# A change to a kernel

A Trainium2 kernel in raw Bass. Each change is traced through the code before it is run; then its result is given, and at the end why.

## The inputs

From the reference program:

~~~python
kernel_name = 'mk_cond_seq_d2_seqx_r4_63f1ce'
~~~

The reference program's inputs, by name, type and shape:

~~~text
x: float32 [64, 64, 256]
cond_256: float32 [64, 64]
L0_cond_attn_gamma_w: float32 [256, 64]
L0_cond_attn_beta_w: float32 [256, 64]
L0_cond_W_q: float32 [256, 256]
L0_cond_W_k: float32 [256, 256]
L0_cond_W_v: float32 [256, 256]
L0_cond_W_o: float32 [256, 256]
L0_cond_attn_alpha_w: float32 [256, 64]
L0_cond_ffn_gamma_w: float32 [256, 64]
L0_cond_ffn_beta_w: float32 [256, 64]
L0_cond_gate_w: float32 [1024, 256]
L0_cond_hidden_w: float32 [1024, 256]
L0_cond_out_w: float32 [256, 1024]
L0_cond_out_b: float32 [256]
L0_cond_ffn_alpha_w: float32 [256, 64]
L1_cond_weight: float32 [256]
L1_cond_bias: float32 [256]
L1_cond_lin_w: float32 [256, 64]
L1_cond_lin_b: float32 [256]
~~~

## The kernel

This version passes the check below. Parts that the changes do not touch are left out, as marked.

~~~python
from contextlib import ExitStack
import numpy as np
import concourse.bass as bass
from concourse import mybir
F32, F32R, BF16, I32 = mybir.dt.float32, mybir.dt.float32r, mybir.dt.bfloat16, mybir.dt.int32
ALU, ACT, AX = mybir.AluOpType, mybir.ActivationFunctionType, mybir.AxisListType
P = 128
B, L, D = 64, 64, 256
HEADS, DH = 16, 16
DT = 64
HID = 4 * D
KD = D // P
SEQ = 8
TOK = SEQ * L
GROUPS = B // SEQ
TT = TOK // P
G = 2
J = 4
CH = HID // P
SCALE = (HEADS / D) ** 0.5
EPS_RMS, EPS_LN = 1e-6, 1e-5
NEWTON = 3
LD_TABLE = 16 * 3
LD_SHIFT = 16 * 5
SETUP_TANH, SETUP_SHIFT = 1, 5
ZEROED = 3
RSQRT_MAGIC = float(0x5F3759DF)
TABLES = ("attn_gamma", "attn_beta", "attn_alpha", "ffn_gamma", "ffn_beta", "ffn_alpha")
GA, BA, AA, GF, BF, AF = range(6)
C_ID, C_PAR, C_NEG, C_BLK, C_ONE, C_ROW, C_SEL = 0, 128, 130, 134, 166, 198, 202
C_END = C_SEL + G * SEQ * 2
# ... lines 32 to 45 left out
def build(nc, x, xT, condT, tabT, linT, linb, lnw, lnb, wqkT, wvT, woT, ghT, outT, outb_dram,
          consts, out):
    with ExitStack() as ctx:
        def sb(name, shape, dt=F32):
            return ctx.enter_context(nc.sbuf_tensor(name, shape, dt))
        def sem(name):
            return ctx.enter_context(nc.semaphore(name))
# ... lines 53 to 59 left out
        gh = sb("gh", [P, 2, KD, 2 * HID], F32R)
# ... lines 61 to 64 left out
        xtok = sb("xtok", [P, TT, D])
# ... lines 66 to 72 left out
        qpair = sb("qpair", [P, G, J, TOK])
# ... lines 74 to 83 left out
        x2s = sb("x2s", [P, 2, KD, TOK], F32R)
        act_t = sb("act_t", [P, 2, TOK])
        hs = sb("hs", [P, 2, 2, TOK], F32R)
        final = sb("final", [P, TT, D])
        shift = sb("shift", [P, TT, D])
        stat = sb("stat", [P, 2, TT, 6])
        mv = sb("mv", [P, 2, TT, 2])
        nt1 = sb("nt1", [P, 3, TT])
        nt3 = sb("nt3", [P, 3, TT])
        nt2 = sb("nt2", [P, 3, P])
        banks = ctx.enter_context(nc.psum_tensor("banks", [P, 8, 512], F32))
        shift_dram = nc.dram_tensor("shift_dram", [B, D], F32, kind="Internal").ap()
# ... lines 96 to 108 left out
        kpair_moved, qpair_moved, out_stored, shift_stored = map(
            sem, ("kpair_moved", "qpair_moved", "out_stored", "shift_stored"))
        zeroed, selectors_ready = sem("zeroed"), sem("selectors_ready")
# ... lines 112 to 114 left out
        k_mm, q_mm, v_mm, s_mm, mt_mm, st_mm, den_mm, o_mm, xt_mm, op_mm, ss_mm, rb_mm, gate_mm, hidden_mm, out_mm, ft_mm = map(
            sem, ("k_mm", "q_mm", "v_mm", "s_mm", "mt_mm", "st_mm", "den_mm", "o_mm", "xt_mm", "op_mm", "ss_mm",
                  "rb_mm", "gate_mm", "hidden_mm", "out_mm", "ft_mm"))
        k_ready, q_ready, v_ready, max_ready, negmax_ready, p_ready = map(
            sem, ("k_ready", "q_ready", "v_ready", "max_ready", "negmax_ready", "p_ready"))
        norm1_steps, xs_scaled, xn_gamma, xn_beta, xs_hi, xs_lo = map(
            sem, ("norm1_steps", "xs_scaled", "xn_gamma", "xn_beta", "xs_hi", "xs_lo"))
        o_steps, o_hi, o_lo, x2_steps, sq_ready, x2_gamma = map(
            sem, ("o_steps", "o_hi", "o_lo", "x2_steps", "sq_ready", "x2_gamma"))
        norm2_steps, x2n_steps, x2s_hi, x2s_lo = map(
            sem, ("norm2_steps", "x2n_steps", "x2s_hi", "x2s_lo"))
        tanh_ready, h_steps, h_hi, h_lo = map(sem, ("tanh_ready", "h_steps", "h_hi", "h_lo"))
        x2_kept, x3_steps, x3_tok, ln_steps, final_steps = map(
            sem, ("x2_kept", "x3_steps", "x3_tok", "ln_steps", "final_steps"))
        stage = (work_b, work_d)
        def ktiles(a):
            return a.rearrange("(k p) n -> p k n", p=P)
        chunks = [(ktiles(wqkT), wqk[:, 0], wqk[:, 1]), (ktiles(woT), wo[:, 0], wo[:, 1])]
        EARLY = len(chunks)
# ... lines 134 to 140 left out
        def stage_view(n):
            flat = stage[n % 2][:, :, :].rearrange("p a n -> p (a n)")
            shape = chunks[n][1].shape
            flat = flat[:, 0:int(np.prod(shape[1:]))]
            return flat if len(shape) == 2 else flat.rearrange("p (a n) -> p a n", a=shape[1])
        def cut_in_slot(c):
            return range(EARLY + 2 * (c - 3), EARLY + 2 * (c - 2)) if 3 <= c <= 5 else ()
        def later(g):
            return not isinstance(g, int) or g > 0
        def table(t, g, m=None):
            if m is not None:
                return tabs[:, t, m, bass.ds(g * SEQ, SEQ)].unsqueeze(2).to_broadcast([P, SEQ, L])
            return tabs[:, t, :, bass.ds(g * SEQ, SEQ)].unsqueeze(3).to_broadcast([P, KD, SEQ, L])
        def by_seq(ap):
            return ap.rearrange("p k (b t) -> p k b t", b=SEQ)
        def by_token(ap):
            return ap.rearrange("p (b t) -> p b t", b=SEQ)
# ... lines 158 to 160 left out
        shift_v = shift_dram.rearrange("(g c b) f -> g b c f", g=GROUPS, c=TT)
        passes = [(k, a, b) for a, b in ((0, 0), (1, 0), (0, 1)) for k in range(KD)]
        RS = 1 + 3 * NEWTON
        N1, N2, LN = 2 * TT + 2 + RS, 1 + RS, 2 * TT + 1 + RS
        X3, FS = 2 * KD, 2 * TT
        block = ctx.enter_context(nc.Block())
        @block.sync
        def _(sp):
            def load_stage(n):
                if n >= 2:
                    sp.wait_ge(stage_hi, n - 1)
                    sp.wait_ge(stage_lo, n - 1)
                sp.dma_start(stage_view(n), chunks[n][0]).then_inc(ld_stage[n % 2], 16)
            def load_x(g):
                if later(g):
                    sp.wait_ge(xt_mm, g)
                sp.dma_start(xtok[:, :, :], x_v[g]).then_inc(ld_x, 16)
            def load_res(g):
                if later(g):
                    sp.wait_ge(x2_steps, 2 * g)
                sp.dma_start(xres[:, :, :], xT_v[g]).then_inc(ld_res, 16)
# ... lines 182 to 187 left out
            def move_pairs(g):
                sp.wait_ge(k_ready, 3 * g + 1)
                for j in range(J):
                    r = slice(32 * j, 32 * j + 32)
                    sp.dma_start(kpair[r, :, j, :], kTb[r, :, :]).then_inc(kpair_moved, 16)
                sp.wait_ge(q_ready, 3 * g + 1)
                for j in range(J):
                    r = slice(32 * j, 32 * j + 32)
                    sp.dma_start(qpair[r, :, j, :], qT[r, :, :]).then_inc(qpair_moved, 16)
# ... lines 197 to 212 left out
            sp.dma_start(shift_dram, cvec[0:B]).then_inc(shift_stored, 16)
            sp.wait_ge(zeroed, ZEROED)
            move_pairs(0)
            load_stage(EARLY + 2)
            load_stage(EARLY + 3)
            load_x(1)
            load_res(0)
            sp.wait_ge(shift_stored, 16)
            for n in range(EARLY + 4, len(chunks)):
                load_stage(n)
            move_pairs(1)
            def step(i, first=False):
                load_x(i + 1)
                load_res(i)
# ... lines 227 to 246 left out
        def _(pe):
            mm = nc.tensor.matmul
            def setup_tables():
                pe.wait_ge(ld_tables, LD_TABLE)
                for t in range(len(TABLES)):
                    for k in range(KD):
                        c = (t * KD + k) * B
                        last = mm(banks[:, c // 512, c % 512:c % 512 + B], tabw[:, t, P * k:P * k + P], cond,
                                  start=True, stop=True)
                last.then_inc(tables_mm, 1)
            def setup_shift():
                pe.wait_ge(ld_lin, LD_SHIFT)
                mm(banks[0:B, 2, 0:D], cond, linw, start=True, stop=True).then_inc(shift_mm, 1)
            def transpose_x(g):
                pe.wait_ge(xs_scaled, g + 1)
                if later(g):
                    pe.wait_ge(p_ready, 4 * g)
                for k in range(KD):
                    for t in range(TT):
                        last = nc.tensor.transpose(banks[:, 4 + k, P * t:P * t + P],
                                                   xtok[:, t, P * k:P * k + P], ident)
                last.then_inc(xt_mm, 1)
# ... lines 269 to 277 left out
            def k_proj(g):
                pe.wait_ge(xs_hi, g + 1)
                project_qk(g, 1, k_mm)
# ... lines 281 to 283 left out
            def v_proj(g):
                if later(g):
                    pe.wait_ge(x2_steps, 2 * g)
                    pe.wait_ge(norm2_steps, N2 * (g - 1) + 1)
                for b in range(SEQ):
                    for k in range(KD):
                        for e in range(2):
                            wcols = wv[:, k, :].rearrange("p (j e d) -> p j e d", e=2, d=DH)[:, :, e, :]
                            last = mm(banks[64 * e:64 * e + 64, 6 + b // 4, P * (b % 4):P * (b % 4) + P],
                                      xn[:, k, L * b:L * b + L], wcols, start=(k == 0), stop=(k == KD - 1))
                last.then_inc(v_mm, 1)
            def scores_for_max(g, n):
# ... lines 296 to 302 left out
                for i in range(4):
                    b = 4 * (n % 2) + i
                    last = mm(banks[:, base + i // 2, 256 * (i % 2):256 * (i % 2) + 256], qpar[:, h, b],
                              kpair[:, h, :, L * b:L * b + L], start=True, stop=True)
                last.then_inc(s_mm, 1)
            def transpose_max(g):
                for e in range(2):
                    r = slice(64 * e, 64 * e + 64)
                    last = nc.tensor.transpose(max_t[r, :], smax[r, :], identb[r, :])
                last.then_inc(mt_mm, 1)
            def scores(g, n):
                h = n // 2
                if n == 0:
                    pe.wait_ge(negmax_ready, g + 1)
                    pe.wait_ge(qpair_moved, 64 * g + 64)
                else:
                    pe.wait_ge(p_ready, 4 * g + n)
                for i in range(4):
                    b = 4 * (n % 2) + i
                    dst = banks[:, 4 + i // 2, 256 * (i % 2):256 * (i % 2) + 256]
                    mm(dst, kpar[:, h, b], qpair[:, h, :, L * b:L * b + L], start=True, stop=False)
                    last = mm(dst, sel[:, SEQ * h + b], negmax[:, :, :], start=False, stop=True)
                last.then_inc(st_mm, 1)
            def attend(g, h):
                pe.wait_ge(p_ready, 4 * g + 2 * h + 2)
                if h:
                    pe.wait_ge(o_steps, 4 * g + 2)
                for j in range(J):
                    last = mm(banks[32 * j:32 * j + 32, 7, :], cst[:, C_BLK:C_BLK + 32], pt[:, :, j, :],
                              start=True, stop=True)
                last.then_inc(den_mm, 1)
                for b in range(SEQ):
                    for j in range(J):
                        last = mm(banks[32 * j:32 * j + 32, 6, L * b:L * b + L], vblk[:, b, J * h + j],
                                  pt[:, b, j, :], start=True, stop=True)
                last.then_inc(o_mm, 1)
# ... lines 339 to 346 left out
            def square_sums(g):
                pe.wait_ge(sq_ready, g + 1)
                for t in range(TT):
                    for k in range(KD):
                        last = mm(banks[32 * t:32 * t + 32, 7, 0:P], cst[:, C_ONE:C_ONE + 32],
                                  work_c[:, k, P * t:P * t + P], start=(k == 0), stop=(k == KD - 1))
                last.then_inc(ss_mm, 1)
            def spread_rms(g):
                pe.wait_ge(norm2_steps, N2 * g + N2)
                if later(g):
                    pe.wait_ge(x3_steps, X3 * g - KD)
                for t in range(TT):
                    last = mm(banks[:, 1, P * t:P * t + P], row[:, t, :], nt2[:, 1, :], start=True, stop=True)
                last.then_inc(rb_mm, 1)
            def gate_hidden(f, c, alternate=False):
                base, back = (2 + 2 * (c % 2), 2) if alternate else (2, 1)
                if c == 0:
                    pe.wait_ge(x2s_hi, KD * f + 1)
                    if later(f):
                        pe.wait_ge(x3_tok, f)
                elif c >= back:
                    pe.wait_ge(h_steps, 2 * CH * f + 2 * (c - back) + 1)
                for part, done in enumerate((gate_mm, hidden_mm)):
                    if c >= back and part:
                        pe.wait_ge(h_steps, 2 * CH * f + 2 * (c - back) + 2)
                    w = HID * part + P * c
                    for n, (k, a, b) in enumerate(passes):
                        if c == 0 and part == 0 and n == 1:
                            pe.wait_ge(x2s_hi, KD * f + KD)
                        if c == 0 and part == 0 and n >= 4:
                            pe.wait_ge(x2s_lo, KD * f + k + 1)
                        last = mm(banks[:, base + part, :], gh[:, a, k, w:w + P], x2s[:, b, k, :],
                                  start=(n == 0), stop=(n == 5))
                    last.then_inc(done, 1)
            def ffn_out(f, c):
                pe.wait_ge(h_hi, CH * f + c + 1)
                pe.wait_ge(h_lo, CH * f + c + 1)
                for m in range(KD):
                    for a, b in ((0, 0), (1, 0), (0, 1)):
                        last = mm(banks[:, m, :], wout[:, a, c, P * m:P * m + P], hs[:, c % 2, b, :],
                                  start=(c == 0 and a == b == 0), stop=(c == CH - 1 and b == 1))
                last.then_inc(out_mm, 1)
            def transpose_out(f):
                for k in range(KD):
                    pe.wait_ge(x3_steps, X3 * f + KD + k + 1)
                    for t in range(TT):
                        c = 256 * (t % 2) + P * k
                        last = nc.tensor.transpose(banks[:, 2 + t // 2, c:c + P],
                                                   work_d[:, k, P * t:P * t + P], ident)
                last.then_inc(ft_mm, 1)
            def head(g, norm2=True, ln=True):
                if norm2:
                    square_sums(g - 1)
                k_proj(g)
                if ln:
                    ffn_out(g - 2, CH - 1)
                v_proj(g)
                if norm2:
                    spread_rms(g - 1)
                if ln:
                    transpose_out(g - 2)
                q_proj(g)
            def main(g, fed=True, more=True):
                f = g - 1
                if fed:
                    gate_hidden(f, 0)
                scores_for_max(g, 0)
                scores_for_max(g, 1)
                if fed:
                    gate_hidden(f, 1)
                    ffn_out(f, 0)
                scores_for_max(g, 2)
                scores_for_max(g, 3)
                if fed:
                    gate_hidden(f, 2)
                pe.wait_ge(max_ready, 4 * g + 4)
                if fed:
                    ffn_out(f, 1)
                transpose_max(g)
                if fed:
                    gate_hidden(f, 3)
                scores(g, 0)
                if fed:
                    ffn_out(f, 2)
                    gate_hidden(f, 4)
                scores(g, 1)
                if fed:
                    ffn_out(f, 3)
                attend(g, 0)
                scores(g, 2)
                if fed:
                    gate_hidden(f, 5)
                scores(g, 3)
                if fed:
                    ffn_out(f, 4)
                attend(g, 1)
                if fed:
                    gate_hidden(f, 6)
                if more:
                    transpose_x(g + 1)
                if fed:
                    ffn_out(f, 5)
                o_proj(g)
                if fed:
                    gate_hidden(f, 7)
                    ffn_out(f, 6)
# ... lines 453 to 484 left out
        def _(act):
            def cut_hi(n):
                act.wait_ge(ld_stage[n % 2], 16 * (n // 2 + 1))
                nc.scalar.activation(chunks[n][1], stage_view(n), ACT.Copy).then_inc(stage_hi, 1)
            def xs_split(g):
                act.wait_ge(xn_beta, g + 1)
                nc.scalar.activation(xs[:, 0], xn[:, :, :], ACT.Copy).then_inc(xs_hi, 1)
# ... lines 492 to 502 left out
            def tanh(f, c, base=2):
                act.wait_ge(gate_mm, CH * f + c + 1)
                if c == 0 and later(f):
                    act.wait_ge(x3_steps, X3 * f)
                if c >= 2 or later(f):
                    act.wait_ge(h_lo, CH * f + c - 1)
                nc.scalar.activation(act_t[:, c % 2, :], banks[:, base, :], ACT.Tanh, scale=0.5)\
                    .then_inc(tanh_ready, 1)
            def hidden_hi(f, c):
                act.wait_ge(h_steps, 2 * CH * f + 2 * c + 2)
                if c >= 2 or later(f):
                    act.wait_ge(out_mm, CH * f + c - 1)
                nc.scalar.activation(hs[:, c % 2, 0, :], act_t[:, c % 2, :], ACT.Copy).then_inc(h_hi, 1)
            def exp(g, n):
                act.wait_ge(st_mm, 4 * g + n + 1)
                act.wait_ge(o_mm, 2 * g + n // 2)
                b = 4 * (n % 2)
                nc.scalar.activation(pt[:, b:b + 4].rearrange("p b j q -> p (b j q)"),
                                     banks[:, 4:6, :].rearrange("p k n -> p (k n)"), ACT.Exp,
                                     scale=SCALE).then_inc(p_ready, 1)
            def o_split(g, h):
                act.wait_ge(o_steps, 4 * g + 2 * h + 2)
                nc.scalar.activation(os_[:, 0, h, :], work_c[:, 1, :], ACT.Copy).then_inc(o_hi, 1)
            def square(g):
                act.wait_ge(x2_steps, 2 * g + 2)
                act.wait_ge(o_lo, 2 * g + 2)
                nc.scalar.activation(work_c[:, :, :], x2[:, :, :], ACT.Square).then_inc(sq_ready, 1)
            def x2_split(g):
# ... lines 531 to 533 left out
            def copy_x3(f):
                act.wait_ge(ft_mm, f + 1)
                if later(f):
                    act.wait_ge(out_stored, 16 * f)
                nc.scalar.activation(final[:, :, :].rearrange("p t n -> p (t n)"),
                                     banks[:, 2:4, :].rearrange("p k n -> p (k n)"), ACT.Copy)\
                    .then_inc(x3_tok, 1)
            def keep_x2(f):
                act.wait_ge(ft_mm, f)
                nc.scalar.activation(work_d[:, :, :], x2[:, :, :], ACT.Copy).then_inc(x2_kept, 1)
            def feed(f, c, base=2):
                tanh(f, c, base)
                hidden_hi(f, c)
            def head(g, norm2=True, ln=True):
                k_out(g)
                v_out(g)
                if ln:
                    copy_x3(g - 2)
                if norm2:
                    x2_split(g - 1)
                    keep_x2(g - 1)
            def main(g, fed=True, more=True):
                f = g - 1
                def fill(c):
                    if fed:
                        feed(f, c)
                    else:
                        for n in cut_in_slot(c):
                            cut_hi(n)
                for c in range(4):
                    fill(c)
                exp(g, 0)
                fill(4)
                exp(g, 1)
                exp(g, 2)
                o_split(g, 0)
                fill(5)
                exp(g, 3)
                o_split(g, 1)
                fill(6)
                if more:
                    xs_split(g + 1)
                if fed:
                    tanh(f, 7)
                square(g)
                if fed:
                    hidden_hi(f, 7)
            cut_hi(0)
            xs_split(0)
            cut_hi(1)
            act.wait_ge(setup_dve, SETUP_TANH)
            nc.scalar.activation(cvec[0:B], cvec[0:B], ACT.Tanh).then_inc(setup_act, 1)
            act.wait_ge(zeroed, ZEROED)
            head(0, norm2=False, ln=False)
            main(0, fed=False)
            head(1, ln=False)
            act.wait_ge(shift_stored, 16)
            main(1)
            head(2)
# ... lines 593 to 598 left out
            keep_x2(GROUPS - 1)
            for c in range(CH):
                feed(GROUPS - 1, c, 2 + 2 * (c % 2))
            copy_x3(GROUPS - 1)
        @block.vector
        def _(dve):
            V = nc.vector
            def rsqrt(steps, n, v, y, t):
                V.tensor_scalar(y.bitcast(I32), v.bitcast(I32), -0.5, RSQRT_MAGIC, ALU.mult, ALU.add)\
                    .then_inc(steps, 1)
                dve.wait_ge(steps, n + 1)
                for r in range(NEWTON):
                    V.tensor_tensor(t, y, y, ALU.mult).then_inc(steps, 1)
                    dve.wait_ge(steps, n + 3 * r + 2)
                    V.scalar_tensor_tensor(out=t, in0=t, scalar=-0.5, in1=v, op0=ALU.mult, op1=ALU.mult)\
                        .then_inc(steps, 1)
                    dve.wait_ge(steps, n + 3 * r + 3)
                    V.scalar_tensor_tensor(out=y, in0=t, scalar=1.5, in1=y, op0=ALU.add, op1=ALU.mult)\
                        .then_inc(steps, 1)
                    dve.wait_ge(steps, n + 3 * r + 4)
            def setup_tables():
                dve.wait_ge(ld_tables, LD_TABLE)
                for e in range(2):
                    V.tensor_copy(identb[64 * e:64 * e + 64, :], ident[64 * e:64 * e + 64, 64 * e:64 * e + 64])\
                        .then_inc(identb_ready, 1)
                dve.wait_ge(tables_mm, 1)
                n = len(TABLES) * KD * B
                V.tensor_copy(tabs[:, :, :, :].rearrange("p t k b -> p (t k b)"),
                              banks[:, 0:2, :].rearrange("p k n -> p (k n)")[:, 0:n]).then_inc(tables_ready, 1)
            def setup_shift():
                dve.wait_ge(ld_lin, LD_SHIFT)
                dve.wait_ge(shift_mm, 1)
                V.tensor_tensor(cvec[0:B], banks[0:B, 2, 0:D], linb_b[0:B], ALU.add).then_inc(setup_dve, 1)
                V.tensor_tensor(w2[:, :], lnw_b, lnw_b, ALU.mult).then_inc(setup_dve, 1)
                dve.wait_ge(setup_act, 1)
                V.tensor_tensor(cvec[0:B], cvec[0:B], lnb_b[0:B], ALU.add).then_inc(setup_dve, 1)
                dve.wait_ge(setup_dve, 3)
                V.tensor_tensor(cvec[0:B], cvec[0:B], lnw_b[0:B], ALU.mult).then_inc(setup_dve, 1)
                dve.wait_ge(setup_dve, 4)
                V.tensor_tensor(cvec[0:B], cvec[0:B], lnb_b[0:B], ALU.add).then_inc(setup_dve, 1)
            def cut_lo(n):
                dve.wait_ge(stage_hi, n + 1)
                V.tensor_tensor(chunks[n][2], stage_view(n), chunks[n][1].bitcast(F32), ALU.subtract)\
                    .then_inc(stage_lo, 1)
            def norm1(g):
                dve.wait_ge(ld_x, 16 * g + 16)
                for t in range(TT):
                    V.bn_stats(stat[:, 0, t, :], xtok[:, t, :]).then_inc(norm1_steps, 1)
                dve.wait_ge(norm1_steps, N1 * g + TT)
                V.memset(nt1[:, 2, :], 0.0)
                for t in range(TT):
                    V.bn_aggr(mv[:, 0, t, :], stat[:, 0, t, :]).then_inc(norm1_steps, 1)
                v, y, t = (nt1[:, i, :] for i in range(3))
                dve.wait_ge(norm1_steps, N1 * g + 2 * TT)
                V.tensor_tensor(t, mv[:, 0, :, 0], mv[:, 0, :, 0], ALU.mult).then_inc(norm1_steps, 1)
                dve.wait_ge(norm1_steps, N1 * g + 2 * TT + 1)
                V.scalar_tensor_tensor(out=v, in0=t, scalar=EPS_RMS, in1=mv[:, 0, :, 1], op0=ALU.add,
                                       op1=ALU.add).then_inc(norm1_steps, 1)
                dve.wait_ge(norm1_steps, N1 * g + 2 * TT + 2)
                rsqrt(norm1_steps, N1 * g + 2 * TT + 2, v, y, t)
            def scale_xn(g):
                dve.wait_ge(xt_mm, g + 1)
                V.tensor_tensor(by_seq(xn[:, :, :]), by_seq(banks[:, 4:6, :]), table(GA, g), ALU.mult)\
                    .then_inc(xn_gamma, 1)
            def q_out(g):
                dve.wait_ge(q_mm, g + 1)
# ... lines 665 to 669 left out
            def max_over_keys(g, n):
                dve.wait_ge(s_mm, 4 * g + n + 1)
                base = 6 - 2 * (n % 2)
                V.tensor_reduce(smax[:, 16 * n:16 * n + 16],
                                banks[:, base:base + 2, :].rearrange("p k (r c) -> p (k r) c", c=L),
                                AX.X, ALU.max).then_inc(max_ready, 1)
            def negate_max(g):
                dve.wait_ge(mt_mm, g + 1)
                V.tensor_tensor(negmax[:, :, :], max_t.unsqueeze(1).to_broadcast([P, J, L]),
                                cst[:, C_NEG:C_NEG + J].unsqueeze(2).to_broadcast([P, J, L]), ALU.mult)\
                    .then_inc(negmax_ready, 1)
            def normalise(g, h):
                dve.wait_ge(den_mm, 2 * g + h + 1)
                V.reciprocal(work_c[:, 0, :], banks[:, 7, :]).then_inc(o_steps, 1)
                dve.wait_ge(o_steps, 4 * g + 2 * h + 1)
                dve.wait_ge(o_mm, 2 * g + h + 1)
                if h:
                    dve.wait_ge(o_hi, 2 * g + 1)
                    dve.wait_ge(o_lo, 2 * g + 1)
                V.tensor_tensor(work_c[:, 1, :], banks[:, 6, :], work_c[:, 0, :], ALU.mult).then_inc(o_steps, 1)
            def residual1(g):
                dve.wait_ge(op_mm, g + 1)
                dve.wait_ge(ld_res, 16 * g + 16)
                V.tensor_tensor(by_seq(work_b[:, :, :]), by_seq(banks[:, 6:8, :]), table(AA, g), ALU.mult)\
                    .then_inc(x2_steps, 1)
                dve.wait_ge(x2_steps, 2 * g + 1)
                V.tensor_tensor(x2[:, :, :], work_b[:, :, :], xres[:, :, :], ALU.add).then_inc(x2_steps, 1)
# ... lines 697 to 712 left out
            def feed(f, c, base=2):
                a = act_t[:, c % 2, :]
                dve.wait_ge(tanh_ready, CH * f + c + 1)
                V.scalar_tensor_tensor(out=a, in0=a, scalar=1.0, in1=banks[:, base, :], op0=ALU.add,
                                       op1=ALU.mult).then_inc(h_steps, 1)
                dve.wait_ge(h_steps, 2 * CH * f + 2 * c + 1)
                dve.wait_ge(hidden_mm, CH * f + c + 1)
                V.scalar_tensor_tensor(out=a, in0=a, scalar=0.5, in1=banks[:, base + 1, :], op0=ALU.mult,
                                       op1=ALU.mult).then_inc(h_steps, 1)
            def residual2(f):
                dve.wait_ge(out_mm, CH * f + CH)
                dve.wait_ge(h_lo, CH * f + CH)
                for m in range(KD):
                    V.scalar_tensor_tensor(
                        out=by_token(act_t[:, m, :]), in0=by_token(banks[:, m, :]), scalar=outb[:, m:m + 1],
                        in1=table(AF, f, m), op0=ALU.add, op1=ALU.mult).then_inc(x3_steps, 1)
                dve.wait_ge(x2_kept, f + 1)
                for m in range(KD):
                    dve.wait_ge(x3_steps, X3 * f + m + 1)
                    V.tensor_tensor(work_d[:, m, :], work_d[:, m, :], act_t[:, m, :], ALU.add).then_inc(x3_steps, 1)
            def layernorm(f):
                dve.wait_ge(x3_tok, f + 1)
                for t in range(TT):
                    V.bn_stats(stat[:, 1, t, :], final[:, t, :]).then_inc(ln_steps, 1)
                dve.wait_ge(ln_steps, LN * f + TT)
                V.memset(nt3[:, 2, :], 0.0)
                for t in range(TT):
                    V.bn_aggr(mv[:, 1, t, :], stat[:, 1, t, :]).then_inc(ln_steps, 1)
                v, y, t = (nt3[:, i, :] for i in range(3))
                dve.wait_ge(ln_steps, LN * f + 2 * TT)
                V.tensor_scalar(v, mv[:, 1, :, 1], EPS_LN, None, ALU.add).then_inc(ln_steps, 1)
                dve.wait_ge(ln_steps, LN * f + 2 * TT + 1)
                rsqrt(ln_steps, LN * f + 2 * TT + 1, v, y, t)
            def finish(f):
                for t in range(TT):
                    V.scalar_tensor_tensor(out=final[:, t, :], in0=final[:, t, :], scalar=mv[:, 1, t, 0:1],
                                           in1=w2[:, :], op0=ALU.subtract, op1=ALU.mult).then_inc(final_steps, 1)
                dve.wait_ge(ld_shift, 32 * f + 32)
                for t in range(TT):
                    dve.wait_ge(final_steps, FS * f + t + 1)
                    V.scalar_tensor_tensor(out=final[:, t, :], in0=final[:, t, :], scalar=nt3[:, 1, t:t + 1],
                                           in1=shift[:, t, :], op0=ALU.mult, op1=ALU.add).then_inc(final_steps, 1)
            def head(g, norm2_=True, ln=True):
                if norm2_:
                    norm2(g - 1)
                if ln:
                    residual2(g - 2)
                if norm2_:
                    scale_x2(g - 1)
                q_out(g)
            def main(g, fed=True, more=True, ln=True):
                f = g - 1
                def fill(c):
                    if fed:
                        feed(f, c)
                    else:
                        for n in cut_in_slot(c):
                            cut_lo(n)
                fill(0)
                max_over_keys(g, 0)
                max_over_keys(g, 1)
                fill(1)
                max_over_keys(g, 2)
                max_over_keys(g, 3)
                fill(2)
                negate_max(g)
                fill(3)
                fill(4)
                if ln:
                    layernorm(g - 2)
                normalise(g, 0)
                if ln:
                    finish(g - 2)
                fill(5)
                if more:
                    norm1(g + 1)
                normalise(g, 1)
                fill(6)
                if more:
                    scale_xn(g + 1)
                residual1(g)
                fill(7)
            norm1(0)
            setup_tables()
            cut_lo(0)
            dve.wait_ge(tables_ready, 1)
            scale_xn(0)
            cut_lo(1)
            setup_shift()
            head(0, norm2_=False, ln=False)
            main(0, fed=False, ln=False)
# ... lines 804 to 813 left out
            for c in range(CH):
                feed(GROUPS - 1, c, 2 + 2 * (c % 2))
                if c == 1:
                    layernorm(GROUPS - 2)
                if c == 3:
                    finish(GROUPS - 2)
            residual2(GROUPS - 1)
            layernorm(GROUPS - 1)
            finish(GROUPS - 1)
        @block.gpsimd
        def _(pool):
            tt = nc.gpsimd.tensor_tensor
            def scale_x(g):
                pool.wait_ge(norm1_steps, N1 * g + N1)
                tt(xtok[:, :, :], xtok[:, :, :], nt1[:, 1, :].unsqueeze(2).to_broadcast([P, TT, D]),
                   ALU.mult).then_inc(xs_scaled, 1)
            def shift_xn(g):
                pool.wait_ge(xn_gamma, g + 1)
                tt(by_seq(xn[:, :, :]), by_seq(xn[:, :, :]), table(BA, g), ALU.add).then_inc(xn_beta, 1)
            def xs_split(g):
                pool.wait_ge(xs_hi, g + 1)
                tt(xs[:, 1], xn[:, :, :], xs[:, 0].bitcast(F32), ALU.subtract).then_inc(xs_lo, 1)
            def o_split(g, h):
                pool.wait_ge(o_hi, 2 * g + h + 1)
                tt(os_[:, 1, h, :], work_c[:, 1, :], os_[:, 0, h, :].bitcast(F32), ALU.subtract).then_inc(o_lo, 1)
# ... lines 839 to 845 left out
            def hidden_lo(f, c):
                pool.wait_ge(h_hi, CH * f + c + 1)
                tt(hs[:, c % 2, 1, :], act_t[:, c % 2, :], hs[:, c % 2, 0, :].bitcast(F32), ALU.subtract)\
                    .then_inc(h_lo, 1)
            def main(g, fed=True, more=True):
                f = g - 1
                def fill(c):
                    if fed:
                        hidden_lo(f, c)
                for c in range(5):
                    fill(c)
                o_split(g, 0)
                fill(5)
                if more:
                    scale_x(g + 1)
                o_split(g, 1)
                fill(6)
                if more:
                    shift_xn(g + 1)
                    xs_split(g + 1)
                x2_by_gamma(g)
                fill(7)
            nc.gpsimd.memset(vblk[:, :, :, :, :], 0.0).then_inc(zeroed, 1)
            nc.gpsimd.memset(kpair[:, :, :, :], 0.0).then_inc(zeroed, 1)
            scale_x(0)
            nc.gpsimd.memset(qpair[:, :, :, :], 0.0).then_inc(zeroed, 1)
            pool.wait_ge(tables_ready, 1)
            shift_xn(0)
            xs_split(0)
            nc.gpsimd.tensor_copy(sel[:, :, :].rearrange("p c (e k) -> p (c e) k", e=2),
                                  cst[:, C_SEL:C_SEL + 2 * G * SEQ].unsqueeze(2).to_broadcast([P, 2 * G * SEQ, L]))\
                .then_inc(selectors_ready, 1)
            nc.gpsimd.tensor_copy(row[:, :, :], cst[:, C_ROW:C_ROW + TT].unsqueeze(2).to_broadcast([P, TT, P]))\
# ... lines 879 to 890 left out
def kernel(x, cond_256, L1_cond_weight, L1_cond_bias, L1_cond_lin_w, L1_cond_lin_b, **w):
    import concourse.bacc as bacc
    from concourse.bass_utils import run_bass_kernel_spmd
    def layer0(name):
        return np.asarray(w["L0_cond_" + name])
# ... lines 896 to 915 left out
    args = [nc.dram_tensor(k, a.shape, mybir.dt.from_np(a.dtype), kind="ExternalInput").ap()
            for k, a in arrays.items()]
    args.append(nc.dram_tensor("y", (B, L, D), F32, kind="ExternalOutput").ap())
# ... lines 919 to 922 left out
~~~

## The check

Each version is built for the chip and then run in the instruction-level simulator with its race detector on. The run must end, and the outputs must be finite and agree with the reference within bounds. A version can fail by a data race, a semaphore race, a deadlock, NaN or inf, wrong values, a read of memory that it has not written, or a refusal by the build. The simulator fills memory that was never written with NaN and refuses most reads of bytes that still belong to an earlier tile.

## Change 1, to the kernel above

~~~diff
--- before.py
+++ after.py
@@ -88,8 +88,7 @@
         shift = sb("shift", [P, TT, D])
         stat = sb("stat", [P, 2, TT, 6])
         mv = sb("mv", [P, 2, TT, 2])
-        nt1 = sb("nt1", [P, 3, TT])
-        nt3 = sb("nt3", [P, 3, TT])
+        nt1 = sb("nt1", [P, 3, 2, TT])
         nt2 = sb("nt2", [P, 3, P])
         banks = ctx.enter_context(nc.psum_tensor("banks", [P, 8, 512], F32))
         shift_dram = nc.dram_tensor("shift_dram", [B, D], F32, kind="Internal").ap()
@@ -117,15 +116,15 @@
                   "rb_mm", "gate_mm", "hidden_mm", "out_mm", "ft_mm"))
         k_ready, q_ready, v_ready, max_ready, negmax_ready, p_ready = map(
             sem, ("k_ready", "q_ready", "v_ready", "max_ready", "negmax_ready", "p_ready"))
-        norm1_steps, xs_scaled, xn_gamma, xn_beta, xs_hi, xs_lo = map(
-            sem, ("norm1_steps", "xs_scaled", "xn_gamma", "xn_beta", "xs_hi", "xs_lo"))
+        nt1_set, x_stats, norm1_steps, xs_scaled, xn_gamma, xn_beta, xs_hi, xs_lo = map(
+            sem, ("nt1_set", "x_stats", "norm1_steps", "xs_scaled", "xn_gamma", "xn_beta", "xs_hi", "xs_lo"))
         o_steps, o_hi, o_lo, x2_steps, sq_ready, x2_gamma = map(
             sem, ("o_steps", "o_hi", "o_lo", "x2_steps", "sq_ready", "x2_gamma"))
         norm2_steps, x2n_steps, x2s_hi, x2s_lo = map(
             sem, ("norm2_steps", "x2n_steps", "x2s_hi", "x2s_lo"))
         tanh_ready, h_steps, h_hi, h_lo = map(sem, ("tanh_ready", "h_steps", "h_hi", "h_lo"))
-        x2_kept, x3_steps, x3_tok, ln_steps, final_steps = map(
-            sem, ("x2_kept", "x3_steps", "x3_tok", "ln_steps", "final_steps"))
+        x2_kept, x3_steps, x3_tok, ln_stats, final_steps = map(
+            sem, ("x2_kept", "x3_steps", "x3_tok", "ln_stats", "final_steps"))
         stage = (work_b, work_d)
         def ktiles(a):
             return a.rearrange("(k p) n -> p k n", p=P)
@@ -161,7 +160,8 @@
         shift_v = shift_dram.rearrange("(g c b) f -> g b c f", g=GROUPS, c=TT)
         passes = [(k, a, b) for a, b in ((0, 0), (1, 0), (0, 1)) for k in range(KD)]
         RS = 1 + 3 * NEWTON
-        N1, N2, LN = 2 * TT + 2 + RS, 1 + RS, 2 * TT + 1 + RS
+        N2 = 1 + RS
+        XS, LS = 2 * TT + 2, 2 * TT + 1
         X3, FS = 2 * KD, 2 * TT
         block = ctx.enter_context(nc.Block())
         @block.sync
@@ -213,9 +213,9 @@
             sp.dma_start(shift_dram, cvec[0:B]).then_inc(shift_stored, 16)
             sp.wait_ge(zeroed, ZEROED)
             move_pairs(0)
+            load_x(1)
             load_stage(EARLY + 2)
             load_stage(EARLY + 3)
-            load_x(1)
             load_res(0)
             sp.wait_ge(shift_stored, 16)
             for n in range(EARLY + 4, len(chunks)):
@@ -310,16 +310,18 @@
                     r = slice(64 * e, 64 * e + 64)
                     last = nc.tensor.transpose(max_t[r, :], smax[r, :], identb[r, :])
                 last.then_inc(mt_mm, 1)
-            def scores(g, n):
-                h = n // 2
+            def scores(g, n, alternate=False):
+                h, base = n // 2, 2 if alternate and n % 2 else 4
                 if n == 0:
                     pe.wait_ge(negmax_ready, g + 1)
                     pe.wait_ge(qpair_moved, 64 * g + 64)
-                else:
+                elif not alternate:
                     pe.wait_ge(p_ready, 4 * g + n)
+                elif n >= 2:
+                    pe.wait_ge(p_ready, 4 * g + n - 1)
                 for i in range(4):
                     b = 4 * (n % 2) + i
-                    dst = banks[:, 4 + i // 2, 256 * (i % 2):256 * (i % 2) + 256]
+                    dst = banks[:, base + i // 2, 256 * (i % 2):256 * (i % 2) + 256]
                     mm(dst, kpar[:, h, b], qpair[:, h, :, L * b:L * b + L], start=True, stop=False)
                     last = mm(dst, sel[:, SEQ * h + b], negmax[:, :, :], start=False, stop=True)
                 last.then_inc(st_mm, 1)
@@ -366,18 +368,22 @@
                         pe.wait_ge(x3_tok, f)
                 elif c >= back:
                     pe.wait_ge(h_steps, 2 * CH * f + 2 * (c - back) + 1)
-                for part, done in enumerate((gate_mm, hidden_mm)):
-                    if c >= back and part:
+                steps = [(part, n) for part in range(2) for n in range(6)]
+                if c == 0:
+                    steps.sort(key=lambda step: step[1] >= 4)
+                for part, n in steps:
+                    k, a, b = passes[n]
+                    if c >= back and part and n == 0:
                         pe.wait_ge(h_steps, 2 * CH * f + 2 * (c - back) + 2)
+                    if c == 0 and part == 0 and n == 1:
+                        pe.wait_ge(x2s_hi, KD * f + KD)
+                    if c == 0 and part == 0 and n >= 4:
+                        pe.wait_ge(x2s_lo, KD * f + k + 1)
                     w = HID * part + P * c
-                    for n, (k, a, b) in enumerate(passes):
-                        if c == 0 and part == 0 and n == 1:
-                            pe.wait_ge(x2s_hi, KD * f + KD)
-                        if c == 0 and part == 0 and n >= 4:
-                            pe.wait_ge(x2s_lo, KD * f + k + 1)
-                        last = mm(banks[:, base + part, :], gh[:, a, k, w:w + P], x2s[:, b, k, :],
-                                  start=(n == 0), stop=(n == 5))
-                    last.then_inc(done, 1)
+                    last = mm(banks[:, base + part, :], gh[:, a, k, w:w + P], x2s[:, b, k, :],
+                              start=(n == 0), stop=(n == 5))
+                    if n == 5:
+                        last.then_inc((gate_mm, hidden_mm)[part], 1)
             def ffn_out(f, c):
                 pe.wait_ge(h_hi, CH * f + c + 1)
                 pe.wait_ge(h_lo, CH * f + c + 1)
@@ -395,11 +401,13 @@
                                                    work_d[:, k, P * t:P * t + P], ident)
                 last.then_inc(ft_mm, 1)
             def head(g, norm2=True, ln=True):
-                if norm2:
+                if ln:
                     square_sums(g - 1)
                 k_proj(g)
                 if ln:
                     ffn_out(g - 2, CH - 1)
+                elif norm2:
+                    square_sums(g - 1)
                 v_proj(g)
                 if norm2:
                     spread_rms(g - 1)
@@ -425,23 +433,24 @@
                 transpose_max(g)
                 if fed:
                     gate_hidden(f, 3)
-                scores(g, 0)
-                if fed:
+                    scores(g, 0)
                     ffn_out(f, 2)
                     gate_hidden(f, 4)
-                scores(g, 1)
-                if fed:
+                    scores(g, 1)
                     ffn_out(f, 3)
-                attend(g, 0)
-                scores(g, 2)
-                if fed:
+                    attend(g, 0)
+                    scores(g, 2)
                     gate_hidden(f, 5)
-                scores(g, 3)
-                if fed:
+                    scores(g, 3)
                     ffn_out(f, 4)
-                attend(g, 1)
-                if fed:
+                    attend(g, 1)
                     gate_hidden(f, 6)
+                else:
+                    for n in range(3):
+                        scores(g, n, alternate=True)
+                    attend(g, 0)
+                    scores(g, 3, alternate=True)
+                    attend(g, 1)
                 if more:
                     transpose_x(g + 1)
                 if fed:
@@ -513,12 +522,13 @@
                 if c >= 2 or later(f):
                     act.wait_ge(out_mm, CH * f + c - 1)
                 nc.scalar.activation(hs[:, c % 2, 0, :], act_t[:, c % 2, :], ACT.Copy).then_inc(h_hi, 1)
-            def exp(g, n):
+            def exp(g, n, base=4):
                 act.wait_ge(st_mm, 4 * g + n + 1)
-                act.wait_ge(o_mm, 2 * g + n // 2)
+                if n >= 2 or later(g):
+                    act.wait_ge(o_mm, 2 * g + n // 2)
                 b = 4 * (n % 2)
                 nc.scalar.activation(pt[:, b:b + 4].rearrange("p b j q -> p (b j q)"),
-                                     banks[:, 4:6, :].rearrange("p k n -> p (k n)"), ACT.Exp,
+                                     banks[:, base:base + 2, :].rearrange("p k n -> p (k n)"), ACT.Exp,
                                      scale=SCALE).then_inc(p_ready, 1)
             def o_split(g, h):
                 act.wait_ge(o_steps, 4 * g + 2 * h + 2)
@@ -539,7 +549,8 @@
                                      banks[:, 2:4, :].rearrange("p k n -> p (k n)"), ACT.Copy)\
                     .then_inc(x3_tok, 1)
             def keep_x2(f):
-                act.wait_ge(ft_mm, f)
+                if later(f):
+                    act.wait_ge(ft_mm, f)
                 nc.scalar.activation(work_d[:, :, :], x2[:, :, :], ACT.Copy).then_inc(x2_kept, 1)
             def feed(f, c, base=2):
                 tanh(f, c, base)
@@ -562,13 +573,14 @@
                             cut_hi(n)
                 for c in range(4):
                     fill(c)
+                odd = 4 if fed else 2
                 exp(g, 0)
                 fill(4)
-                exp(g, 1)
+                exp(g, 1, odd)
                 exp(g, 2)
                 o_split(g, 0)
                 fill(5)
-                exp(g, 3)
+                exp(g, 3, odd)
                 o_split(g, 1)
                 fill(6)
                 if more:
@@ -583,7 +595,7 @@
             cut_hi(1)
             act.wait_ge(setup_dve, SETUP_TANH)
             nc.scalar.activation(cvec[0:B], cvec[0:B], ACT.Tanh).then_inc(setup_act, 1)
-            act.wait_ge(zeroed, ZEROED)
+            act.wait_ge(zeroed, 1)
             head(0, norm2=False, ln=False)
             main(0, fed=False)
             head(1, ln=False)
@@ -599,7 +611,6 @@
             keep_x2(GROUPS - 1)
             for c in range(CH):
                 feed(GROUPS - 1, c, 2 + 2 * (c % 2))
-            copy_x3(GROUPS - 1)
         @block.vector
         def _(dve):
             V = nc.vector
@@ -640,22 +651,31 @@
                 dve.wait_ge(stage_hi, n + 1)
                 V.tensor_tensor(chunks[n][2], stage_view(n), chunks[n][1].bitcast(F32), ALU.subtract)\
                     .then_inc(stage_lo, 1)
-            def norm1(g):
+            def stats_x(g):
                 dve.wait_ge(ld_x, 16 * g + 16)
                 for t in range(TT):
-                    V.bn_stats(stat[:, 0, t, :], xtok[:, t, :]).then_inc(norm1_steps, 1)
-                dve.wait_ge(norm1_steps, N1 * g + TT)
-                V.memset(nt1[:, 2, :], 0.0)
+                    V.bn_stats(stat[:, 0, t, :], xtok[:, t, :]).then_inc(x_stats, 1)
+                dve.wait_ge(x_stats, XS * g + TT)
+                V.memset(nt1[:, 2, 0, :], 0.0)
                 for t in range(TT):
-                    V.bn_aggr(mv[:, 0, t, :], stat[:, 0, t, :]).then_inc(norm1_steps, 1)
-                v, y, t = (nt1[:, i, :] for i in range(3))
-                dve.wait_ge(norm1_steps, N1 * g + 2 * TT)
-                V.tensor_tensor(t, mv[:, 0, :, 0], mv[:, 0, :, 0], ALU.mult).then_inc(norm1_steps, 1)
-                dve.wait_ge(norm1_steps, N1 * g + 2 * TT + 1)
-                V.scalar_tensor_tensor(out=v, in0=t, scalar=EPS_RMS, in1=mv[:, 0, :, 1], op0=ALU.add,
-                                       op1=ALU.add).then_inc(norm1_steps, 1)
-                dve.wait_ge(norm1_steps, N1 * g + 2 * TT + 2)
-                rsqrt(norm1_steps, N1 * g + 2 * TT + 2, v, y, t)
+                    V.bn_aggr(mv[:, 0, t, :], stat[:, 0, t, :]).then_inc(x_stats, 1)
+                dve.wait_ge(x_stats, XS * g + 2 * TT)
+                V.tensor_tensor(nt1[:, 2, 0, :], mv[:, 0, :, 0], mv[:, 0, :, 0], ALU.mult).then_inc(x_stats, 1)
+                dve.wait_ge(x_stats, XS * g + 2 * TT + 1)
+                V.scalar_tensor_tensor(out=nt1[:, 0, 0, :], in0=nt1[:, 2, 0, :], scalar=EPS_RMS,
+                                       in1=mv[:, 0, :, 1], op0=ALU.add, op1=ALU.add).then_inc(x_stats, 1)
+            def stats_x3(f, tile=lambda t: final[:, t, :]):
+                for t in range(TT):
+                    V.bn_stats(stat[:, 1, t, :], tile(t)).then_inc(ln_stats, 1)
+                dve.wait_ge(ln_stats, LS * f + TT)
+                V.memset(nt1[:, 2, 1, :], 0.0)
+                for t in range(TT):
+                    V.bn_aggr(mv[:, 1, t, :], stat[:, 1, t, :]).then_inc(ln_stats, 1)
+                dve.wait_ge(ln_stats, LS * f + 2 * TT)
+                V.tensor_scalar(nt1[:, 0, 1, :], mv[:, 1, :, 1], EPS_LN, None, ALU.add).then_inc(ln_stats, 1)
+            def rsqrt_both(n):
+                v, y, t = (nt1[:, i].rearrange("p a t -> p (a t)") for i in range(3))
+                rsqrt(norm1_steps, RS * n, v, y, t)
             def scale_xn(g):
                 dve.wait_ge(xt_mm, g + 1)
                 V.tensor_tensor(by_seq(xn[:, :, :]), by_seq(banks[:, 4:6, :]), table(GA, g), ALU.mult)\
@@ -730,27 +750,14 @@
                 for m in range(KD):
                     dve.wait_ge(x3_steps, X3 * f + m + 1)
                     V.tensor_tensor(work_d[:, m, :], work_d[:, m, :], act_t[:, m, :], ALU.add).then_inc(x3_steps, 1)
-            def layernorm(f):
-                dve.wait_ge(x3_tok, f + 1)
+            def finish(f, tile=lambda t: final[:, t, :]):
                 for t in range(TT):
-                    V.bn_stats(stat[:, 1, t, :], final[:, t, :]).then_inc(ln_steps, 1)
-                dve.wait_ge(ln_steps, LN * f + TT)
-                V.memset(nt3[:, 2, :], 0.0)
-                for t in range(TT):
-                    V.bn_aggr(mv[:, 1, t, :], stat[:, 1, t, :]).then_inc(ln_steps, 1)
-                v, y, t = (nt3[:, i, :] for i in range(3))
-                dve.wait_ge(ln_steps, LN * f + 2 * TT)
-                V.tensor_scalar(v, mv[:, 1, :, 1], EPS_LN, None, ALU.add).then_inc(ln_steps, 1)
-                dve.wait_ge(ln_steps, LN * f + 2 * TT + 1)
-                rsqrt(ln_steps, LN * f + 2 * TT + 1, v, y, t)
-            def finish(f):
-                for t in range(TT):
-                    V.scalar_tensor_tensor(out=final[:, t, :], in0=final[:, t, :], scalar=mv[:, 1, t, 0:1],
+                    V.scalar_tensor_tensor(out=final[:, t, :], in0=tile(t), scalar=mv[:, 1, t, 0:1],
                                            in1=w2[:, :], op0=ALU.subtract, op1=ALU.mult).then_inc(final_steps, 1)
                 dve.wait_ge(ld_shift, 32 * f + 32)
                 for t in range(TT):
                     dve.wait_ge(final_steps, FS * f + t + 1)
-                    V.scalar_tensor_tensor(out=final[:, t, :], in0=final[:, t, :], scalar=nt3[:, 1, t:t + 1],
+                    V.scalar_tensor_tensor(out=final[:, t, :], in0=final[:, t, :], scalar=nt1[:, 1, 1, t:t + 1],
                                            in1=shift[:, t, :], op0=ALU.mult, op1=ALU.add).then_inc(final_steps, 1)
             def head(g, norm2_=True, ln=True):
                 if norm2_:
@@ -776,27 +783,37 @@
                 max_over_keys(g, 3)
                 fill(2)
                 negate_max(g)
+                if more:
+                    stats_x(g + 1)
                 fill(3)
+                if ln:
+                    dve.wait_ge(x3_tok, g - 1)
+                    stats_x3(g - 2)
+                if more:
+                    dve.wait_ge(x_stats, XS * (g + 2))
+                if ln:
+                    dve.wait_ge(ln_stats, LS * (g - 1))
+                rsqrt_both(g + 1)
                 fill(4)
                 if ln:
-                    layernorm(g - 2)
+                    finish(g - 2)
                 normalise(g, 0)
-                if ln:
-                    finish(g - 2)
                 fill(5)
-                if more:
-                    norm1(g + 1)
                 normalise(g, 1)
                 fill(6)
                 if more:
                     scale_xn(g + 1)
                 residual1(g)
                 fill(7)
-            norm1(0)
+            V.memset(nt1[:, :, :, :], 1.0).then_inc(nt1_set, 1)
+            dve.wait_ge(nt1_set, 1)
+            stats_x(0)
+            dve.wait_ge(x_stats, XS)
+            rsqrt_both(0)
             setup_tables()
-            cut_lo(0)
             dve.wait_ge(tables_ready, 1)
             scale_xn(0)
+            cut_lo(0)
             cut_lo(1)
             setup_shift()
             head(0, norm2_=False, ln=False)
@@ -814,18 +831,27 @@
             for c in range(CH):
                 feed(GROUPS - 1, c, 2 + 2 * (c % 2))
                 if c == 1:
-                    layernorm(GROUPS - 2)
+                    dve.wait_ge(x3_tok, GROUPS - 1)
+                    stats_x3(GROUPS - 2)
+                    dve.wait_ge(ln_stats, LS * (GROUPS - 1))
+                    rsqrt_both(GROUPS + 1)
                 if c == 3:
                     finish(GROUPS - 2)
             residual2(GROUPS - 1)
-            layernorm(GROUPS - 1)
-            finish(GROUPS - 1)
+            def in_banks(t):
+                return banks[:, 2 + t // 2, 256 * (t % 2):256 * (t % 2) + D]
+            dve.wait_ge(ft_mm, GROUPS)
+            stats_x3(GROUPS - 1, in_banks)
+            dve.wait_ge(ln_stats, LS * GROUPS)
+            rsqrt_both(GROUPS + 2)
+            dve.wait_ge(out_stored, 16 * (GROUPS - 1))
+            finish(GROUPS - 1, in_banks)
         @block.gpsimd
         def _(pool):
             tt = nc.gpsimd.tensor_tensor
             def scale_x(g):
-                pool.wait_ge(norm1_steps, N1 * g + N1)
-                tt(xtok[:, :, :], xtok[:, :, :], nt1[:, 1, :].unsqueeze(2).to_broadcast([P, TT, D]),
+                pool.wait_ge(norm1_steps, RS * g + RS)
+                tt(xtok[:, :, :], xtok[:, :, :], nt1[:, 1, 0, :].unsqueeze(2).to_broadcast([P, TT, D]),
                    ALU.mult).then_inc(xs_scaled, 1)
             def shift_xn(g):
                 pool.wait_ge(xn_gamma, g + 1)
@@ -854,10 +880,10 @@
                         hidden_lo(f, c)
                 for c in range(5):
                     fill(c)
+                    if more and c == 3:
+                        scale_x(g + 1)
                 o_split(g, 0)
                 fill(5)
-                if more:
-                    scale_x(g + 1)
                 o_split(g, 1)
                 fill(6)
                 if more:
@@ -868,10 +894,10 @@
             nc.gpsimd.memset(vblk[:, :, :, :, :], 0.0).then_inc(zeroed, 1)
             nc.gpsimd.memset(kpair[:, :, :, :], 0.0).then_inc(zeroed, 1)
             scale_x(0)
-            nc.gpsimd.memset(qpair[:, :, :, :], 0.0).then_inc(zeroed, 1)
             pool.wait_ge(tables_ready, 1)
             shift_xn(0)
             xs_split(0)
+            nc.gpsimd.memset(qpair[:, :, :, :], 0.0).then_inc(zeroed, 1)
             nc.gpsimd.tensor_copy(sel[:, :, :].rearrange("p c (e k) -> p (c e) k", e=2),
                                   cst[:, C_SEL:C_SEL + 2 * G * SEQ].unsqueeze(2).to_broadcast([P, 2 * G * SEQ, L]))\
                 .then_inc(selectors_ready, 1)
~~~

### Trace

1. The hunks in order.
   - Buffers: `nt1` becomes [P,3,2,TT] and `nt3` goes.
   - Semaphores: `nt1_set`, `x_stats` and `ln_stats` come in, `ln_steps` goes.
   - Constants: `XS`, `LS` replace `N1`, `LN`.
   - Sync: `load_x(1)` moves ahead of `load_stage(4)` and `load_stage(5)`.
   - PE: `scores` may use banks 2,3. `gate_hidden` reorders c == 0. `square_sums` moves after `k_proj` for g = 1. The unfed `main` is regrouped.
   - ACT: `exp` takes a base, trivial waits become conditional, the `zeroed` wait drops to 1, the last `copy_x3` goes.
   - DVE: statistics are split from a joint `rsqrt_both`. `finish` can read PSUM and moves before `normalise(g, 0)`. `cut_lo(0)` follows `scale_xn(0)`.
   - Pool: `scale_x(g+1)` moves to c == 3, and the `qpair` memset moves after `xs_split(0)`.

2. Counts. TT = 4, so XS = 10 and LS = 9. `stats_x` increments 4 + 4 + 1 + 1 = 10; `stats_x3` 4 + 4 + 1 = 9. `rsqrt` increments 1 + 9 = RS = 10. Calls of `rsqrt_both` run n = 0 in setup, g+1 = 1..8 in main (outside any `if more`), then 9 and 10 in the tail. No index is skipped. Pool `scale_x(g+1)` waits `RS*(g+1)+RS`, the end of call g+1. The wait `XS*(g+2)` is the end of `stats_x(g+1)`, and `LS*(g-1)` the end of `stats_x3(g-2)`. These agree.

3. Is half of `nt1` read unwritten or as garbage? `V.memset(nt1[:, :, :, :], 1.0).then_inc(nt1_set, 1)` and the wait come first. Mains 0 and 1 have no layernorm, so half 1 of v stays 1.0. With `more=False`, half 0 keeps the old variance, finite. `rsqrt` writes y and t, never v, so a repeated call stays sound. The inner `(a t)` is contiguous.

4. Can `rsqrt_both(g+1)` overwrite y while Pool still reads `nt1[:, 1, 0, :]` in `scale_x(g)`? DVE ran `scale_xn(g)` in main(g-1), waiting `xt_mm` g+1; PE's `transpose_x(g)` waited `xs_scaled` g+1. The read has ended. `finish` reads `nt1[:, 1, 1, t]` on DVE itself, and before the next call DVE waits for later increments of its own: `o_steps` in `normalise(g, 0)`, `h_steps` in the tail's feeds. The in-place multiply of `xtok` waits on the joint rsqrt, which follows the `x_stats` wait, so bn_stats has read.

5. Does the earlier `stats_x(g+1)` deadlock? In main(0) it waits `ld_x` 32 before `fill(3)`, where chunks 2 and 3 are cut. With the old Sync order `load_stage(4)` would wait `stage_lo` 3 before `load_x(1)`, a cycle. The moved line breaks it: `load_x(1)` waits only for `xt_mm` 1 and follows `move_pairs(0)`, whose waits are k and q of head(0). For g = 1, `load_x(2)` stands after `move_pairs(1)` (head(1)), with `xt_mm` 2 from main(0). Beyond its first two lines `step` is not printed; `load_x(i+1)` is its first act, waiting for main(i-1).

6. Setup order. `cut_lo(0)` now waits behind `scale_xn(0)`, so `stage_lo` 1 is later. Does a load needed by `scale_xn(0)` sit behind `load_stage(2)`? The old `cut_lo(0)` already followed `norm1(0)` (x) and `setup_tables` (tables, `ident`), so those loads had to precede it; the chain adds no other visible load. Pool's `qpair` memset waits for `xs_hi` 1 and `tables_ready`; ACT reaches `xs_split(0)` after `cut_hi(0)`. Sync still waits `zeroed` 3 before moving pairs.

7. ACT's `wait_ge(zeroed, 1)`: could another memset meet it? All three increments are on Pool, `vblk` first. The Trainium skill's GPSIMD engine reference warns that consecutive Pool instructions do not hold the cores together, but says an instruction completes only when all eight cores are done; the skill's PSUM page calls the GpSimd queue strict FIFO. The first completion is therefore `vblk`, which `v_out` fills by its name (body left out). `kpair` and `qpair` receive the Sync moves, after 3. `k_out` is unprinted; its visible product for Sync is `kTb`.

8. Unfed scores. n = 0: banks 4,5, after `negmax_ready` and `qpair_moved`. n = 1: banks 2,3, no wait. Who last used 2,3? `shift_mm` wrote bank 2; DVE's `setup_shift` read it before `q_out(0)`, whose `q_ready` precedes `qpair_moved` 64. The q and k projections' banks are unprinted. n = 2 overwrites 4,5 after `p_ready` 1, exp 0. n = 3 overwrites 2,3 after `p_ready` 2, exp 1. ACT uses `odd` = 2 for exps 1 and 3, matching. PE: scores 0,1,2, attend 0 (`p_ready` 2), scores 3, attend 1 (`p_ready` 4). exp 2 needs `st_mm` 3 and `o_mm` 1, both reachable, and the latter protects `pt`. `attend(0,1)` passed `p_ready` 4 before `gate_hidden(0,0)` writes banks 2,3 in main(1).

9. `gate_hidden` c == 0: the stable sort gives part 0 n 0..3, part 1 n 0..3, part 0 n 4,5, part 1 n 4,5. The open groups are in banks 2 and 3, one each, so neither start clears the other's written bits. `x2s_hi` is awaited at n = 0 and 1 of part 0, and `x2s_lo` k+1 at n = 4,5 of part 0, before part 1 uses them. For c > 0 the order is as before, with the `h_steps` wait at part 1 n = 0.

10. head(1): `k_proj(1)` before `square_sums(0)`. ACT's `xs_split(1)` precedes `square(0)`, so no cycle. `square_sums` still precedes `v_proj`, which waits `norm2_steps` 1. Does `k_proj` lose an order that `sq_ready` gave? `project_qk` is left out; if it used 4,5, `xs_hi` follows `scale_xn`'s read of them. Not decidable further.

11. `finish(g-2)` before `normalise(g, 0)`: it waits `ld_shift`, from a Sync load whose body is unprinted; no printed wait ties it to normalise. `final` is in place by `x3_tok` g-1. Pool's `scale_x(g+1)` at c == 3 waits for DVE's rsqrt, which follows feed 3; feed 3 needs `h_lo` of earlier chunks only, already issued by Pool.

12. Tail. `in_banks(t)` = banks 2 + t//2, column 256*(t%2), width 256: exactly where `transpose_out` puts tile t, k at 128*k. DVE waits `ft_mm` 8, PE's final transposes. The removed copy carried two waits: `ft_mm` 8 and `out_stored` 16*7, both now on DVE before the first write to `final`. `x3_tok` is awaited at most to 7. One PSUM input per instruction (`w2` is SBUF) is legal. `stats_x3(6)` and `finish(6)` have come before, and DVE's `h_steps` waits in the feeds after them cover them, so `mv[:, 1]` and `nt1` half 1 are free.

13. Weighing. No printed line yields a fault. The riskiest new access is `scores(0, 1, alternate=True)` into banks 2,3 without its own wait; the inherited `qpair_moved` wait and, for the reuse, `p_ready` 2 and 4 close it. Residual doubt lies in the unprinted projection banks and Sync `step`. The forecast is a pass.

Verdict before the run: it passes the check (chance of passing: 86 in 100).

### Result

The version passed the check.

## Why change 1 passed

A near version deadlocked:

~~~text
DeadlockException: Deadlock detected!
simulate(): machine quiescent with 67 timeline(s) still parked — deadlock:
  core 0 I-2074: parked on SemWait { wait: SyncWait { sync_type: semaphore, id: 106, ant_name: Some("ld_stage0"), wait_mode: sem_ge_imm, wait_value: Some(48), wait_reg: None }, receive_overhead_ns: 8 }
  core 0 I-2548: parked on SemWait { wait: SyncWait { sync_type: semaphore, id: 103, ant_name: Some("ld_x"), wait_mode: sem_ge_imm, wait_value: Some(32), wait_reg: None }, receive_overhead_ns: 7 }
[cut]
~~~

From that version to this one:

~~~diff
--- before.py
+++ after.py
@@ -214,7 +214,7 @@
             sp.wait_ge(zeroed, ZEROED)
             move_pairs(0)
+            load_x(1)
             load_stage(EARLY + 2)
             load_stage(EARLY + 3)
-            load_x(1)
             load_res(0)
             sp.wait_ge(shift_stored, 16)
~~~

The riskiest move is `stats_x(g + 1)`, now placed before `fill(3)`. In main(0) it waits `ld_x` 32, which only `load_x(1)` supplies. `fill(3)` cuts chunks 2 and 3, so it gives `stage_lo` its third increment.

In this version Sync issues `load_x(1)` after `move_pairs(0)` and before `load_stage(EARLY + 2)`. Its own wait, `xt_mm` 1, was met in setup.

The near version had `load_stage(4)` first, which waits `stage_lo` 3. Sync waited for DVE's `cut_lo(2)`, and DVE waited in `stats_x(1)` for the load behind it. The message shows the DVE end, `ld_x` 32 = 16*1 + 16. It also shows `ld_stage0` 48, which is `cut_hi(4)` on ACT, since 16*(4//2 + 1) = 48: a victim of the load that never issued. Sync's own wait is in the cut part, but the code and the one moved line fix it: load 4 never landed, and ACT, already at `cut_hi(4)`, had given `stage_hi` 3, so `load_stage(4)` can only have been held by `stage_lo` 3.

Before the change, `norm1(g + 1)` stood after `fill(5)`, past the cuts of every chunk up to 7, so the old order was safe. The deciding rule, that a queue's later load cannot pass its blocked wait, follows from the code; the message agrees.

The trace in hindsight. The forecast was right. Step 5 decided it: it named the cycle through `stage_lo` 3 and the moved `load_x(1)` line, which the near run's `ld_x` 32 fits. Step 13 ranks `scores(0, 1, alternate=True)` as riskiest, though the run points to the load order. Steps 3, 5, 6, 7, 8, 10 and 11 lean on left-out lines: the call of main(1), the calls of `step`, PE's setup order, `k_out` and `v_out`, the projection banks, and the `ld_shift` load. The pass settles those doubts for the simulator; the chip is not run.

To carry over. When a wait for a load is moved earlier on a compute engine, list every load ahead of it on the issuing queue, and check that none of their waits needs an increment which that engine now issues later.
